# A change to a kernel

A Trainium2 kernel in raw Bass. Each change is traced through the code before it is run; then its result is given, and at the end why.

## The inputs

From the reference program:

~~~python
kernel_name = 'mk_hybrid_d1_jaxref_r8_b0eea7'
~~~

The reference program's inputs, by name, type and shape:

~~~text
L0_attn_a_x: float32 [4, 1024, 128]
L0_attn_a_Wv: float32 [128, 256]
L0_attn_a_bv: float32 [256]
L0_attn_a_Wg: float32 [128, 256]
L0_attn_a_bg: float32 [256]
L0_attn_a_Win: float32 [128, 128]
L0_attn_a_bin_: float32 [128]
L0_attn_a_Wout: float32 [256, 128]
L0_attn_a_bout: float32 [128]
L0_attn_a_g_qq: float32 [128]
L0_attn_a_b_qq: float32 [128]
L0_attn_a_g_qk: float32 [128]
L0_attn_a_b_qk: float32 [128]
L0_attn_a_g_lq: float32 [128]
L0_attn_a_b_lq: float32 [128]
L0_attn_a_g_lk: float32 [128]
L0_attn_a_b_lk: float32 [128]
L0_attn_b_q_w: float32 [16, 64, 128]
L0_attn_b_q_b: float32 [16, 1, 64]
L0_attn_b_k_w: float32 [16, 64, 128]
L0_attn_b_k_b: float32 [16, 1, 64]
L0_attn_b_v_w: float32 [16, 64, 128]
L0_attn_b_v_b: float32 [16, 1, 64]
L0_attn_b_l_w: float32 [128, 1024]
L0_attn_b_l_b: float32 [1, 128]
L0_ffn_Wr: float32 [128, 8]
L0_ffn_W1: float32 [8, 128, 512]
L0_ffn_b1: float32 [8, 512]
L0_ffn_W2: float32 [8, 512, 128]
L0_ffn_b2: float32 [8, 128]
~~~

## The kernel

This version passes the check below. Parts that the changes do not touch are left out, as marked.

~~~python
from contextlib import ExitStack
import concourse.bass as bass
from concourse import mybir
F32 = mybir.dt.float32
F32R = mybir.dt.float32r
BF16 = mybir.dt.bfloat16
U32 = mybir.dt.uint32
I32 = mybir.dt.int32
ALU = mybir.AluOpType
ACT = mybir.ActivationFunctionType
X_AXIS = mybir.AxisListType.X
P = 128
B = 4
S = 1024
T = S // P
HALF = 512
GROUP = 32
INNER = 256
EH = INNER // P
E = 8
CAP = int(S / E * 1.25)
HID = 512
HC = HID // P
SLOTS = E * CAP
ST = SLOTS // P
HEADS = 16
HD = 64
PAIRS = HEADS // 2
EPS = 1e-5
NEWTON = 3
SKIPPED = float(4 * B * SLOTS)
WQ, WQ2, WK, WV = 0, P, 2 * P, 3 * P
def bass_hybrid(nc, x, wv, bv, wg, win, wout, bout, cols_a, wr, w1, b1, w2, b2, wqkv, bqk, bvv, wl, bl, out):
    with ExitStack() as keep:
        def sb(name, shape, dt=F32, stack=keep):
            return stack.enter_context(nc.sbuf_tensor(name, shape, dt))
        def sem(name):
            return keep.enter_context(nc.semaphore(name))
        bank = keep.enter_context(nc.psum_tensor("bank", [P, 8, HALF], F32))
        xres = sb("xres", [P, B * T, P])
        xhat = sb("xhat", [P, T, P])
        xhat_r = sb("xhat_r", [P, T, P])
# ... lines 43 to 45 left out
        stats = sb("stats", [P, 2 * T, 6])
        meanvar = sb("meanvar", [P, 2 * T, 2])
        rstd = sb("rstd", [P, 2 * T])
# ... lines 49 to 54 stand in the diff
        b1_sb = sb("b1_sb", [P, E * HC])
        b2_sb = sb("b2_sb", [P, E])
        wr_sb = sb("wr_sb", [P, E])
        before = sb("before", [P, P], BF16)
        ones = sb("ones", [P, P], BF16)
        rev = sb("rev", [P, E])
        rowbase = sb("rowbase", [P, B, E])
# ... lines 62 to 68 left out
        xslots = nc.dram_tensor("xslots", [B * SLOTS, P], F32, kind="Internal").ap()
# ... lines 70 to 74 left out
        load_r = sem("load_r")
# ... lines 76 to 80 left out
        pool_step = sem("pool_step")
        dve_step = sem("dve_step")
# ... lines 83 to 88 stand in the diff
        a_feat, a_vbias, a_u, a_at = sem("a_feat"), sem("a_vbias"), sem("a_u"), sem("a_at")
# ... lines 90 to 95 stand in the diff
        f_gb = [sem("f_gb0"), sem("f_gb1")]
        c_dup = [sem("c_dup0"), sem("c_dup1")]
# ... lines 98 to 104 left out
        g_sc, g_ld, g_st, g_comb = (sem(n) for n in ("g_sc", "g_ld", "g_st", "g_comb"))
# ... lines 106 to 109 left out
        def hold(engine, s, value):
            engine.wait_ge(s, value)
            engine.sem_inc(waits, 1)
        class Steps:
            def __init__(self, engine, s):
                self.engine, self.sem, self.n = engine, s, 0
            def wait(self):
                self.engine.wait_ge(self.sem, self.n)
            def done(self, ins):
                self.n = self.n + 1
                ins.then_inc(self.sem, 1)
            def then(self, ins):
                self.done(ins)
                self.wait()
        per_row = {
            a_xproj: 2, a_gproj: 4, a_vproj: 4, a_lktr: 2, a_sq: 2, a_sl: 2, a_kv: 4, a_o: 4, a_out: 2,
            a_xs: 2, a_gs: 4, a_v: 4, a_lkt: 2, a_usq: 2, a_feat: 4, a_vbias: 4, a_u: 2, a_at: 2, a_state: T - 1,
            a_gated: 4, a_res: 2,
            f_lg: 1, f_pos: 1, f_str: 3, f_h: E, f_y: E, f_ytr: 3, f_sub: 1, f_exp: 1, f_m: 1, f_idx: 1,
# ... lines 129 to 156 stand in the diff
            xb = xres[:, bass.ds(row * T, T), :]
            v.wait_ge(la_xhat, 2 * (row + 1))
            step.done(nc.vector.tensor_tensor(xb, xb, bias[:].unsqueeze(1).to_broadcast([P, T, P]), ALU.add))
        def xT_scalar(a, row, bk):
            for h in range(2):
                c = slice(h * HALF, (h + 1) * HALF)
                a.wait_ge(la_tr, 2 * row + h + 1)
                nc.scalar.activation(xT[:, c], bank[:, bk + h, :], ACT.Copy).then_inc(la_xT, 1)
                a.wait_ge(la_xT, 2 * row + h + 1)
                nc.scalar.activation(xT_hi[:, c], xT[:, c], ACT.Copy).then_inc(la_hi, 1)
        def xT_lo_vector(v, row):
            for h in range(2):
                c = slice(h * HALF, (h + 1) * HALF)
                v.wait_ge(la_hi, 2 * row + h + 1)
                nc.vector.tensor_tensor(xT_lo[:, c], xT[:, c], xT_hi[:, c].bitcast(F32), ALU.subtract).then_inc(la_lo, 1)
# ... lines 172 to 175 left out
        def a_turn_tensor(pe, row, bk):
            for h in range(2):
                pe.wait_ge(la_xhat, 2 * row + h + 1)
                half_turned(xhat, h, bk + h).then_inc(la_tr, 1)
        def route_turn_tensor(pe, k, bk):
            for h in range(2):
                pe.wait_ge(lf_xhat, 2 * k + h + 1)
                half_turned(route_rows(k), h, bk + h).then_inc(lf_tr, 1)
        def route_turn_scalar(a, k, bk):
            for h in range(2):
                a.wait_ge(lf_tr, 2 * k + h + 1)
                nc.scalar.activation(xT_r[:, h * HALF:(h + 1) * HALF], bank[:, bk + h, :], ACT.Copy).then_inc(lf_xT, 1)
        def cols(i, n=P):
            return slice(i * n, (i + 1) * n)
        stage_f = keep
        def small(name, dt=F32):
            return sb(name, [P, T, E], dt, stack=stage_f)
        lg, ex, pr, eq, key, pr2, tmp = (small(n) for n in ("lg", "ex", "pr", "eq", "key", "pr2", "tmp"))
# ... lines 194 to 199 stand in the diff
        wtok = sb("wtok", [P, 2, T], stack=stage_f)
        wtok_ring = sb("wtok_ring", [P, B, 2 * T], stack=stage_f)
        rowf = sb("rowf", [P, 2, T], stack=stage_f)
        skip = sb("skip", [P, 2, T], stack=stage_f)
        row_g = sb("row_g", [P, 2, T], U32, stack=stage_f)
        row_ring = sb("row_ring", [P, B, 2 * T], U32, stack=stage_f)
        row_s = sb("row_s", [P, 2, T], U32, stack=stage_f)
        slots_sb = sb("slots_sb", [P, ST, P], stack=stage_f)
        xsT = sb("xsT", [P, SLOTS], stack=stage_f)
# ... lines 209 to 215 stand in the diff
        def logits_tensor(pe, k, bk):
            pe.wait_ge(lf_xT, 2 * k + 2)
# ... lines 218 to 227 stand in the diff
            ins.then_inc(f_pos, 1)
        def slots_tensor(pe, m, src, places):
            pe.wait_ge(f_ld, 16 * (m + 1))
            for bk, lo, hi in places:
                for i in range(lo, hi):
                    ins = nc.tensor.transpose(bank[:, bk, cols(i - lo)], src[:, i, :], ident[:])
                ins.then_inc(f_str, 1)
        def experts_tensor(pe, m, beside, residual=None):
# ... lines 236 to 242 left out
            def down(e):
# ... lines 244 to 246 left out
                if e >= 2:
                    pe.wait_ge(f_ya, E * m + e - 1)
# ... lines 249 to 261 left out
            beside(E)
            pe.wait_ge(f_ya, E * (m + 1))
            for bk, lo, hi in TR:
# ... lines 265 to 290 stand in the diff
                if e == E:
                    pe.wait_ge(f_ya, E * B - 1)
                    for h in range(2):
                        pe.wait_ge(m_xhat, h + 1)
                        for t in range(4):
                            ins = nc.tensor.transpose(bank[:, LN_MAIN + h, t * P:(t + 1) * P], xhat[:, 4 * h + t, :], ident[:])
                        ins.then_inc(m_tr, 1)
            return beside
        def first_norm_scalar(a):
            def beside(e):
                if e == E:
                    for h in range(2):
                        c = slice(h * HALF, (h + 1) * HALF)
                        a.wait_ge(m_tr, h + 1)
                        nc.scalar.activation(xT[:, c], bank[:, LN_MAIN + h, :], ACT.Copy).then_inc(m_xT, 1)
            return beside
        def probs_scalar(a, m):
            a.wait_ge(f_sub, m + 1)
            nc.scalar.activation(ex[:], lg[:], ACT.Exp).then_inc(f_exp, 1)
        def slots_scalar(a, m, places):
            for i, (bk, lo, hi) in enumerate(places):
                a.wait_ge(f_str, 3 * m + i + 1)
                nc.scalar.activation(xsT[:, lo * P:hi * P], bank[:, bk, 0:(hi - lo) * P], ACT.Copy).then_inc(f_xs, 1)
        def experts_scalar(a, m, beside, kept_st=None):
# ... lines 315 to 322 left out
            def answer(e):
                a.wait_ge(f_y, E * m + e + 1)
                nc.scalar.activation(yT[:, cols(e, CAP)], bank[:, 6 + e % 2, 0:CAP], ACT.Identity,
                                     bias=b2_sb[:, e:e + 1]).then_inc(f_ya, 1)
# ... lines 327 to 335 left out
            for i, (bk, lo, hi) in enumerate(TR):
                a.wait_ge(f_ytr, 3 * m + i + 1)
                nc.scalar.activation(slots_sb[:, lo:hi, :], bank[:, bk, 0:(hi - lo) * P].rearrange("p (t c) -> p t c", c=P),
                                     ACT.Copy).then_inc(f_ys, 1)
        def logits_vector(v, step, m, bk):
            v.wait_ge(f_lg, m + 1)
            logits = bank[:, bk, 0:T * E].rearrange("p (t e) -> p t e", e=E)
            step.then(nc.vector.tensor_reduce(nmax[:], logits, X_AXIS, ALU.max))
# ... lines 344 to 349 stand in the diff
            p_now = pr
            for k in range(2):
                step.then(nc.vector.tensor_reduce(ptop[:, k, :], p_now[:], X_AXIS, ALU.max))
                step.then(nc.vector.tensor_tensor(eq[:], p_now[:], over_e(ptop[:, k, :]), ALU.is_equal))
                step.then(nc.vector.tensor_tensor(key[:], eq[:], rev[:].unsqueeze(1).to_broadcast([P, T, E]), ALU.mult))
                step.then(nc.vector.tensor_reduce(rk[:], key[:], X_AXIS, ALU.max))
                step.then(nc.vector.tensor_tensor(oh[:, k], key[:], over_e(rk[:]), ALU.is_equal))
                if k == 0:
                    step.then(nc.vector.scalar_tensor_tensor(out=pr2[:], in0=oh[:, 0], scalar=-2.0, in1=pr[:],
# ... lines 359 to 383 stand in the diff
                                                wtok_ring[:, bass.ds(b, 1), :].rearrange("p a c -> p (a c)")))
            if tiles[0] == 0:
                hold(v, f_ga[k], 16 * T * m)
            if k == 1 and tiles[0] == 0:
                hold(v, f_comb, 2 * T * m + T)
            for t in tiles:
                xr = xres[:, bass.ds(b * T + t, 1), :].rearrange("p a c -> p (a c)")
                nc.vector.scalar_tensor_tensor(out=xr, in0=yg[:, k, t, :], scalar=wtok[:, k, t:t + 1], in1=xr,
                                               op0=ALU.mult, op1=ALU.add).then_inc(f_comb, 1)
# ... lines 393 to 396 left out
        def scatter(p, m):
            hold(p, f_idx, m + 1)
            for k in range(2):
                for t in range(T):
                    nc.gpsimd.indirect_dma_start(out=xslots[:, :], out_offset=bass.IndirectOffsetOnAxis(ap=row_s[:, k, t:t + 1], axis=0),
                                                 in_=route_rows(m - 1)[:, t, :], in_offset=None,
                                                 bounds_check=B * SLOTS - 1, oob_is_err=False).then_inc(f_sc, 16)
        def gather(p, step, m, b):
# ... lines 405 to 408 left out
            for k in range(2):
                for t in range(T):
                    nc.gpsimd.indirect_dma_start(out=yg[:, k, t, :], out_offset=None, in_=yslots[:, :],
                                                 in_offset=bass.IndirectOffsetOnAxis(ap=row_g[:, k, t:t + 1], axis=0),
                                                 bounds_check=B * SLOTS - 1, oob_is_err=False).then_inc(f_ga[k], 16)
        def load_slots(sp, m, b):
            hold(sp, f_st, 16 * m)
            hold(sp, f_sc, 256 * m)
            sp.dma_start(slots_sb[:], xslots[bass.ds(b * SLOTS, SLOTS), :].rearrange("(i p) c -> p i c", p=P)).then_inc(f_ld, 16)
        def store_slots(sp, m, b):
            hold(sp, f_ys, 3 * (m + 1))
            sp.dma_start(yslots[bass.ds(b * SLOTS, SLOTS), :].rearrange("(i p) c -> p i c", p=P), slots_sb[:]).then_inc(f_st, 16)
        stage_a = ExitStack()
        xhat_r1 = sb("xhat_r1", [P, T, P], stack=stage_a)
        xT_hi, xT_lo = (sb(n, [P, S], F32R, stack=stage_a) for n in ("xT_hi", "xT_lo"))
# ... lines 424 to 428 left out
        ca = sb("ca", [P, 11], stack=stage_a)
        m_quad = sb("m_quad", [P, P], stack=stage_a)
        m_lin = sb("m_lin", [P, P], stack=stage_a)
        base = sb("base", [P, S], stack=stage_a)
        qqT, qkT, lqT, lkT = (sb(n, [P, S], stack=stage_a) for n in ("qqT", "qkT", "lqT", "lkT"))
        gateT = sb("gateT", [P, EH, S], stack=stage_a)
        vact = sb("vact", [P, T, INNER], stack=stage_a)
        lk = sb("lk", [P, T, P], stack=stage_a)
# ... lines 437 to 457 stand in the diff
                    x_hi, x_lo, o = xT_hi[:, cols(h, HALF)], xT_lo[:, cols(h, HALF)], bank[:, 4 - 2 * e + h, :]
# ... lines 459 to 466 stand in the diff
                x_hi, x_lo, o = xT_hi[:, cols(t)], xT_lo[:, cols(t)], bank[:, V_BANK[t // 2], cols(t % 2, INNER)]
                nc.tensor.matmul(o, x_hi, wa_hi[:, WVA:], start=True, stop=False)
                nc.tensor.matmul(o, x_hi, wa_lo[:, WVA:], start=False, stop=False)
                ins = nc.tensor.matmul(o, x_lo, wa_hi[:, WVA:], start=False, stop=True)
# ... lines 471 to 489 stand in the diff
                                       start=True, stop=True)
# ... lines 491 to 497 stand in the diff
                if t % 4 == 3:
                    ins.then_inc(a_sl, 1)
            pe.wait_ge(a_v, 4 * r + 4)
            pe.wait_ge(a_lkt, 2 * r + 2)
            for t in range(T - 1):
                ins = nc.tensor.matmul(bank[:, KV_BANK[t], cols(t % 2, INNER)], lk[:, t, :], vact[:, t, :],
# ... lines 504 to 516 stand in the diff
                        if e == 0:
                            pe.wait_ge(a_state, 7 * r + t)
# ... lines 519 to 524 stand in the diff
                slots_tensor(pe, slots, slots_sb, TR)
            pe.wait_ge(a_gated, 4 * r + 4)
# ... lines 527 to 532 left out
            if turn:
                a_turn_tensor(pe, row + 1, LN_NEXT)
        def a_scalar(a, row, route=None, turn=False):
# ... lines 536 to 549 stand in the diff
            for h in range(2):
                a.wait_ge(a_lktr, 2 * r + h + 1)
                nc.scalar.activation(lk[:, 4 * h:4 * h + 4, :], bank[:, 4 + h, :].rearrange("p (t c) -> p t c", c=P),
                                     ACT.Copy).then_inc(a_lkt, 1)
            for h in range(2):
# ... lines 555 to 576 stand in the diff
                    out=relu_m[:, cols(h, HALF)].rearrange("p (t c) -> p t c", c=P),
                    in0=bank[:, 2 + h, :].rearrange("p (t c) -> p t c", c=P), scalar=0.0,
                    in1=m_quad[:].unsqueeze(1).to_broadcast([P, 4, P]), op0=ALU.max, op1=ALU.mult).then_inc(a_u, 1)
            for h in range(2):
                v.wait_ge(a_sl, 2 * r + h + 1)
                step.done(nc.vector.tensor_tensor(
                    attnT[:, cols(h, HALF)].rearrange("p (t c) -> p t c", c=P),
                    bank[:, h, :].rearrange("p (t c) -> p t c", c=P),
                    m_lin[:].unsqueeze(1).to_broadcast([P, 4, P]), ALU.mult))
            step.wait()
            for h in range(2):
# ... lines 588 to 595 stand in the diff
                if t == 1:
                    nc.vector.tensor_copy(state[:, t, :], kv).then_inc(a_state, 1)
# ... lines 598 to 616 stand in the diff
                nc.vector.tensor_tensor(xr, bank[:, 6 + h, :].rearrange("p (t c) -> p t c", c=P), xr, ALU.add).then_inc(a_res, 1)
            hold(v, a_res, 2 * r + 2)
# ... lines 619 to 634 left out
        PJ = (6, 7)
# ... lines 636 to 730 left out
        def qk_evac(a, pi, k, src):
# ... lines 732 to 735 left out
            dst = (kst if k < 2 else qst)[par][:, cols(k % 2, HALF)].rearrange("p (b c) -> p b c", c=HALF // 2)
            c, scale = ((2, 1.0), (2, 1.0), (0, HD ** -0.5), (1, HD ** -0.5))[k]
# ... lines 738 to 854 left out
        def chunk_piece(pe, g, r, first, q):
# ... lines 856 to 874 left out
            elif kind == "pos":
                pos = bank[:, bk, 0:T * E].rearrange("p (t e) -> p t e", e=E)
# ... lines 877 to 896 left out
        def chunk_scalar(a, g):
            b = g // STEPS
            n, kind, i = CHUNK[g]
            src = bank[:, PJ[1], :]
# ... lines 901 to 926 left out
        def row_of(b, t):
            return xres[:, b * T + t, :]
        def stats_vector(v, step, c0, b, tiles):
            for t in tiles:
                step.done(nc.vector.bn_stats(stats[:, c0 + t, :], row_of(b, t)))
        def aggr_vector(v, step, c0):
            step.wait()
            for t in range(T):
                ins = nc.vector.bn_aggr(meanvar[:, c0 + t, :], stats[:, c0 + t, :])
            step.done(ins)
        def newton_vector(v, step, c0, rounds, first):
            c = slice(c0, c0 + T)
            y, z = rstd[:, c], newton[:, c]
            step.wait()
            if first:
                step.then(nc.vector.tensor_scalar(varp[:, c], meanvar[:, c, 1], EPS, None, ALU.add))
                step.done(nc.vector.tensor_scalar(half_var[:, c], varp[:, c], -0.5, None, ALU.mult))
                step.then(nc.vector.tensor_scalar(z.bitcast(I32), varp[:, c].bitcast(I32), 1, None, ALU.arith_shift_right))
                step.then(nc.vector.tensor_tensor(y.bitcast(I32), magic[:, c], z.bitcast(I32), ALU.subtract))
            for _ in range(rounds):
                step.then(nc.vector.tensor_tensor(z, y, y, ALU.mult))
                step.then(nc.vector.tensor_tensor(z, z, half_var[:, c], ALU.mult))
                step.then(nc.vector.scalar_tensor_tensor(out=y, in0=z, scalar=1.5, in1=y, op0=ALU.add, op1=ALU.mult))
        def xhat_vector(v, c0, b, xh, half, done):
            for t in range(4 * half, 4 * half + 4):
                c = c0 + t
                ins = nc.vector.tensor_scalar(xh[:, t, :], row_of(b, t), meanvar[:, c, 0:1], rstd[:, c:c + 1], ALU.subtract, ALU.mult)
            ins.then_inc(done, 1)
        def c_norm_vector(v, step, b, piece):
            c0 = T
# ... lines 957 to 974 left out
        def f_norm_vector(v, step, b, piece):
            fb, c0 = (b - 1) % B, 0
# ... lines 977 to 1044 left out
        def first_combine_vector(v, step, fb, k, tiles):
# ... lines 1046 to 1050 left out
            src = yg if fb == 1 else yg2
# ... lines 1052 to 1232 left out
        def c_sync(sp):
            k_swap(sp, 0)
            for g in range(LAST + 1):
# ... lines 1236 to 1239 left out
                slots = slice(fb * SLOTS, (fb + 1) * SLOTS)
# ... lines 1241 to 1304 left out
        SPREAD = [(0, 0, 4), (1, 4, 8), (5, 8, ST)]
# ... lines 1306 to 1312 left out
        def spread_vector(v, step, m, b):
            v.wait_ge(f_pos, m + 1)
            pos = bank[:, 1, 0:T * E].rearrange("p (t e) -> p t e", e=E)
# ... lines 1316 to 1320 left out
            for t in range(T):
                nc.vector.tensor_tensor(oh_t[t][:], slot_no[:].unsqueeze(1).to_broadcast([P, E, CAP]),
                                        place[:, t, :].unsqueeze(2).to_broadcast([P, E, CAP]), ALU.is_equal).then_inc(t_oh, 1)
# ... lines 1324 to 1330 left out
            nc.vector.tensor_copy(row_ring[:, b, :], rowf[:].rearrange("p k t -> p (k t)")).then_inc(f_idx, 1)
# ... lines 1332 to 1342 left out
        def last_norm_tensor(pe):
            def beside(e):
                if e == 2:
                    route_turn_tensor(pe, B - 1, LN_ROUTE)
                if e == 3:
                    logits_tensor(pe, B - 1, LN_ROUTE)
                if e == 6:
                    positions(pe, B)
            return beside
        def last_norm_scalar(a):
            def beside(e):
                if e == 2:
                    route_turn_scalar(a, B - 1, LN_ROUTE)
                if e == 3:
                    probs_scalar(a, B)
            return beside
        def gather_last(p):
# ... lines 1360 to 1362 left out
            for h in range(2):
                for t in range(4 * h, 4 * h + 4):
                    for k in range(2):
                        c = k * T + t
                        nc.gpsimd.indirect_dma_start(out=yg[:, k, t, :], out_offset=None, in_=yslots[:, :],
                                                     in_offset=bass.IndirectOffsetOnAxis(ap=row_ring[:, B - 1, c:c + 1], axis=0),
                                                     bounds_check=B * SLOTS - 1, oob_is_err=False).then_inc(f_ga[h], 16)
        def combine_last(v):
            for h in range(2):
                v.wait_ge(f_ga[h], 16 * T * (B - 1))
                for k in range(2):
                    if k == 1:
                        v.wait_ge(f_comb, 2 * T * B + T * h + 4)
                    for t in range(4 * h, 4 * h + 4):
                        c = k * T + t
                        nc.vector.scalar_tensor_tensor(out=row_of(B - 1, t), in0=yg[:, k, t, :], scalar=wtok_ring[:, B - 1, c:c + 1],
                                                       in1=row_of(B - 1, t), op0=ALU.mult, op1=ALU.add).then_inc(f_comb, 1)
# ... lines 1380 to 1382 left out
        def _(sp):
            xv = x.rearrange("(t p) c -> p t c", p=P)
            sp.dma_start(xres[:, 0:T, :], xv[:, 0:T, :]).then_inc(load_x0, 16)
            for dst, src in ((wa_sb[:, 0:P], win), (wa_sb[:, WG:WVA], wg), (wa_sb[:, WVA:], wv), (ca[:], cols_a)):
                sp.dma_start(dst, src).then_inc(load_a, 16)
# ... lines 1388 to 1391 left out
            sp.dma_start(wr_sb[:], wr).then_inc(load_r, 16)
# ... lines 1393 to 1396 left out
            sp.wait_ge(zeroed, ZEROED)
            sp.dma_start(w1_sb[:], w1.rearrange("e p h -> p e h")).then_inc(load_f, 16)
            sp.dma_start(w2_sb[:], w2.rearrange("e (c p) n -> p e c n", p=P)).then_inc(load_f, 16)
            sp.dma_start(wqkv_sb[:], wqkv).then_inc(load_c, 16)
# ... lines 1401 to 1411 stand in the diff
            store_slots(sp, B, B - 2)
            hold(sp, g_comb, 2 * T * B)
# ... lines 1414 to 1422 left out
        def _(p):
# ... lines 1424 to 1435 left out
            step.wait()
# ... lines 1437 to 1450 left out
            p.wait_ge(load_a, 112)
            for slots, i in [(d, i) for d in (xslots, yslots) for i in range(B * ST // T)]:
# ... lines 1453 to 1458 stand in the diff
            split_last(p)
            c_gather(p, B, range(2))
            gather_last(p)
        @block.scalar
        def _(a):
            a.wait_ge(consts, 1)
            xT_scalar(a, 0, LN_MAIN)
# ... lines 1466 to 1478 stand in the diff
            slots_scalar(a, B, TR[:2] + [(0, *TR[2][1:])])
            experts_scalar(a, B, last_norm_scalar(a))
            slots_scalar(a, B + 1, SPREAD)
            experts_scalar(a, B + 1, lambda e: None, 16 * (B + 1))
        @block.vector
        def _(v):
# ... lines 1485 to 1512 stand in the diff
            for k in range(2):
                f_combine_vector(v, step, B, k, range(T))
            combine_last(v)
        @block.tensor
        def _(pe):
# ... lines 1518 to 1531 stand in the diff
            spread_tensor(pe, B)
            experts_tensor(pe, B + 1, lambda e: None)
ZEROED = 2 * 16 * (B * ST // T)
# ... lines 1535 to 1565 left out
~~~

## The check

Each version is built for the chip and then run in the instruction-level simulator with its race detector on. The run must end, and the outputs must be finite and agree with the reference within bounds. A version can fail by a data race, a semaphore race, a deadlock, NaN or inf, wrong values, a read of memory that it has not written, or a refusal by the build. The simulator fills memory that was never written with NaN and refuses most reads of bytes that still belong to an earlier tile. The race detector takes semaphore waits and drains, with what follows from them, as order. Queue order serves between TensorE's matmuls and transposes, except in the row-tile case below; on another engine it does not order a compute instruction's write after an earlier compute instruction's read, whatever the distance. It also counts as data races, when nothing orders them, two engines on one PSUM bank and 32-partition quadrant, reads included; two matmuls from different row tiles of one tiling mode into one bank and quadrant; and two Pool instructions in which different Q7 cores both read or both write the same 16 partitions, the cores being counted from each operand's start partition. A wait on an engine's compute instruction covers its earlier compute instructions. Most reads of SBUF or PSUM bytes last written under another tensor's name are refused, padding included.

## Change 1, to the kernel above

~~~diff
--- before.py
+++ after.py
@@ -49,6 +49,7 @@
         half_var = sb("half_var", [P, 2 * T])
         varp = sb("varp", [P, 2 * T])
         newton = sb("newton", [P, 2 * T])
+        shift = sb("shift", [P, 2 * T])
         magic = sb("magic", [P, 2 * T], I32)
         w1_sb = sb("w1_sb", [P, E, HID])
         w2_sb = sb("w2_sb", [P, E, HC, P])
@@ -83,6 +84,7 @@
         zeroed = sem("zeroed")
         la_xhat, la_tr, la_xT, la_hi, la_lo = (sem(n) for n in ("la_xhat", "la_tr", "la_xT", "la_hi", "la_lo"))
         lf_xhat, lf_tr, lf_xT = (sem(n) for n in ("lf_xhat", "lf_tr", "lf_xT"))
+        la_rstd, lf_rstd = sem("la_rstd"), sem("lf_rstd")
         a_xproj, a_gproj, a_vproj, a_lktr = sem("a_xproj"), sem("a_gproj"), sem("a_vproj"), sem("a_lktr")
         a_sq, a_sl, a_kv, a_o, a_out = sem("a_sq"), sem("a_sl"), sem("a_kv"), sem("a_o"), sem("a_out")
         a_xs, a_gs, a_v, a_lkt, a_usq = sem("a_xs"), sem("a_gs"), sem("a_v"), sem("a_lkt"), sem("a_usq")
@@ -90,6 +92,7 @@
         a_state, a_gated, a_res = sem("a_state"), sem("a_gated"), sem("a_res")
         f_lg, f_pos, f_str, f_h, f_y, f_ytr = (sem(n) for n in ("f_lg", "f_pos", "f_str", "f_h", "f_y", "f_ytr"))
         f_sub, f_exp, f_m, f_idx = sem("f_sub"), sem("f_exp"), sem("f_m"), sem("f_idx")
+        f_kept = sem("f_kept")
         f_xs, f_ha, f_ya, f_ys = (sem(n) for n in ("f_xs", "f_ha", "f_ya", "f_ys"))
         f_sc, f_ld, f_st, f_comb = (sem(n) for n in ("f_sc", "f_ld", "f_st", "f_comb"))
         f_ga = [sem("f_ga0"), sem("f_ga1")]
@@ -129,28 +132,46 @@
             f_xs: 3, f_ha: E, f_ya: E, f_ys: 3, f_ld: 16, f_st: 16, f_comb: 2 * T,
         }
         LN_ROUTE, LN_MAIN, LN_NEXT, LN_BESIDE = 0, 5, 2, 4
-        def a_norm_vector(v, step, row, part):
-            if part == 0:
-                stats_vector(v, step, T, row, range(T))
-                aggr_vector(v, step, T)
-                return
+        def shift_vector(v, step, c0, done):
+            c = slice(c0, c0 + T)
+            step.wait()
+            nc.vector.scalar_tensor_tensor(out=shift[:, c], in0=meanvar[:, c, 0], scalar=-1.0, in1=rstd[:, c],
+                                           op0=ALU.mult, op1=ALU.mult).then_inc(done, 1)
+        def a_rstd_vector(v, step, row):
+            if row > 1:
+                v.wait_ge(la_xhat, 2 * row)
             newton_vector(v, step, T, NEWTON, True)
-            if row > 0:
-                v.wait_ge(la_tr, 2 * row)
+            shift_vector(v, step, T, la_rstd)
+        def route_rstd_vector(v, step, k):
+            if k > 0:
+                v.wait_ge(lf_xhat, 2 * k)
+            newton_vector(v, step, 0, NEWTON, True)
+            shift_vector(v, step, 0, lf_rstd)
+        def xhat_scalar(c0, b, xh, half, done):
+            for t in range(4 * half, 4 * half + 4):
+                c = c0 + t
+                ins = nc.scalar.activation(xh[:, t, :], row_of(b, t), ACT.Identity, bias=shift[:, c:c + 1], scale=rstd[:, c:c + 1])
+            ins.then_inc(done, 1)
+        def a_rows_scalar(a, row, half):
+            a.wait_ge(la_rstd, row)
+            a.wait_ge(la_tr, 2 * row)
+            xhat_scalar(T, row, xhat, half, la_xhat)
+        def route_norm_scalar(a, k):
+            a.wait_ge(lf_rstd, k + 1)
+            if k == 0:
+                a.wait_ge(zeroed, ZEROED)
+            elif k == 2:
+                a.wait_ge(f_sc, 256 * 2)
             for half in range(2):
-                xhat_vector(v, T, row, xhat, half, la_xhat)
-        def route_norm_vector(v, step, k):
+                xhat_scalar(0, k, route_rows(k), half, lf_xhat)
+        def last_norm_vector(v, step):
+            k = B - 1
             stats_vector(v, step, 0, k, range(T))
             aggr_vector(v, step, 0)
             newton_vector(v, step, 0, NEWTON, True)
-            if k == 0:
-                v.wait_ge(zeroed, ZEROED)
-            elif k == 2:
-                v.wait_ge(f_sc, 256)
-            elif k == B - 1:
-                v.wait_ge(g_sc, 256 * B)
+            v.wait_ge(g_sc, 256 * B)
             for half in range(2):
-                xhat_vector(v, 0, k, route_rows(k), half, lf_xhat)
+                xhat_vector(v, 0, k, xhat_r, half, lf_xhat)
         def route_rows(k):
             return xhat_r1 if k == 1 else xhat_r
         def bias_vector(v, step, row, bias):
@@ -194,6 +215,7 @@
         oh, oh_row, oh_kept = (sb(n, [P, 2, T, E], stack=stage_f) for n in ("oh", "oh_row", "oh_kept"))
         chosen = small("chosen", BF16)
         rowmat, keepmat = small("rowmat"), small("keepmat")
+        halves_4, halves_2 = (sb(f"halves_{n}", [P, 2 * T, n], stack=stage_f) for n in (4, 2))
         nmax, rsum, rinv, rk = (sb(n, [P, T], stack=stage_f) for n in ("nmax", "rsum", "rinv", "rk"))
         ptop = sb("ptop", [P, 2, T], stack=stage_f)
         kept = sb("kept", [P, 2, T], stack=stage_f)
@@ -209,7 +231,7 @@
         hT = sb("hT", [P, 2, HC, CAP], stack=stage_f)
         yT = sb("yT", [P, SLOTS], stack=stage_f)
         yg = sb("yg", [P, 2, T, P], stack=stage_f)
-        THIRD_A, THIRD_C = 4, 1
+        POS_A, POS_F = (5, HALF - T * E), (1, 0)
         TR = [(2, 0, 4), (3, 4, 8), (4, 8, ST)]
         def over_e(t):
             return t.unsqueeze(2).to_broadcast([P, T, E])
@@ -218,10 +240,12 @@
             for t in range(T):
                 ins = nc.tensor.matmul(bank[:, bk, t * E:(t + 1) * E], xT_r[:, cols(t)], wr_sb[:], start=True, stop=True)
             ins.then_inc(f_lg, 1)
-        def positions(pe, m):
+        def positions(pe, m, at):
             pe.wait_ge(f_m, m + 1)
-            pos = bank[:, 1, 0:T * E].rearrange("p (t e) -> p t e", e=E)
-            nc.tensor.matmul(bank[:, 1, 0:T * E], before[:], chosen[:].rearrange("p t e -> p (t e)"), start=True, stop=False)
+            bk, c = at
+            flat = bank[:, bk, c:c + T * E]
+            pos = flat.rearrange("p (t e) -> p t e", e=E)
+            nc.tensor.matmul(flat, before[:], chosen[:].rearrange("p t e -> p (t e)"), start=True, stop=False)
             for t in range(T - 1):
                 ins = nc.tensor.matmul(pos[:, t + 1:T, :], ones[:], chosen[:, t:t + 1, :].to_broadcast([P, T - 1 - t, E]),
                                        start=False, stop=(t == T - 2))
@@ -265,26 +289,10 @@
                 for i in range(lo, hi):
                     ins = nc.tensor.transpose(bank[:, bk, cols(i - lo)], yT[:, cols(i)], ident[:])
                 ins.then_inc(f_ytr, 1)
-        def between_tensor(pe):
+        def third_places_tensor(pe):
             def beside(e):
-                if e == 4:
-                    route_turn_tensor(pe, 2, LN_ROUTE)
-                if e == 5:
-                    logits_tensor(pe, 2, LN_ROUTE)
-                if e == 7:
-                    positions(pe, 3)
-                if e == E:
-                    pe.wait_ge(f_ya, 2 * E - 1)
-                    a_turn_tensor(pe, 3, LN_MAIN)
-            return beside
-        def between_scalar(a):
-            def beside(e):
-                if e == 4:
-                    route_turn_scalar(a, 2, LN_ROUTE)
-                if e == 5:
-                    probs_scalar(a, 3)
-                if e == E:
-                    xT_scalar(a, 3, LN_MAIN)
+                if e == 3:
+                    positions(pe, 3, POS_F)
             return beside
         def first_norm_tensor(pe):
             def beside(e):
@@ -344,6 +352,8 @@
             nc.vector.tensor_tensor(lg[:], logits, over_e(nmax[:]), ALU.subtract).then_inc(f_sub, 1)
         def choose_vector(v, step, m):
             v.wait_ge(f_exp, m + 1)
+            if m > 1:
+                v.wait_ge(f_idx, m)
             step.then(nc.vector.tensor_reduce(rsum[:], ex[:], X_AXIS, ALU.add))
             step.then(nc.vector.reciprocal(rinv[:], rsum[:]))
             step.then(nc.vector.tensor_tensor(pr[:], ex[:], over_e(rinv[:]), ALU.mult))
@@ -359,25 +369,37 @@
                                                              op0=ALU.mult, op1=ALU.add))
                     p_now = pr2
             nc.vector.tensor_tensor(chosen[:], oh[:, 0], oh[:, 1], ALU.add).then_inc(f_m, 1)
-        def place_vector(v, step, m, b):
+        def over_experts_gpsimd(step, dst, src, n, op):
+            a, b = halves_4[:, 0:n, :], halves_2[:, 0:n, :]
+            step.then(nc.gpsimd.tensor_tensor(a, src[:, :, 0:4], src[:, :, 4:8], op))
+            step.then(nc.gpsimd.tensor_tensor(b, a[:, :, 0:2], a[:, :, 2:4], op))
+            step.then(nc.gpsimd.tensor_tensor(dst.unsqueeze(2), b[:, :, 0:1], b[:, :, 1:2], op))
+        def kept_vector(v, step, m, at):
             v.wait_ge(f_pos, m + 1)
-            pos = bank[:, 1, 0:T * E].rearrange("p (t e) -> p t e", e=E)
+            if m > 1:
+                v.wait_ge(f_idx, m)
+            bk, c = at
+            pos = bank[:, bk, c:c + T * E].rearrange("p (t e) -> p t e", e=E)
             step.done(nc.vector.tensor_scalar(keepmat[:], pos, float(CAP), None, ALU.is_lt))
-            step.then(nc.vector.tensor_scalar(tmp[:], pos, float(CAP - 1), None, ALU.min))
-            step.then(nc.vector.tensor_tensor(rowmat[:], tmp[:],
-                                              rowbase[:, bass.ds(b, 1), :].to_broadcast([P, T, E]), ALU.add))
-            step.done(nc.vector.tensor_tensor(oh_row[:], oh[:], rowmat[:].unsqueeze(1).to_broadcast([P, 2, T, E]), ALU.mult))
-            step.then(nc.vector.tensor_tensor(oh_kept[:], oh[:], keepmat[:].unsqueeze(1).to_broadcast([P, 2, T, E]), ALU.mult))
-            step.done(nc.vector.tensor_reduce(rowf[:], oh_row[:], X_AXIS, ALU.add))
-            step.then(nc.vector.tensor_reduce(kept[:], oh_kept[:], X_AXIS, ALU.add))
-            step.done(nc.vector.tensor_copy(row_ring[:, bass.ds(b, 1), :].rearrange("p a c -> p (a c)"),
-                                            rowf[:].rearrange("p k t -> p (k t)")))
-            step.then(nc.vector.tensor_scalar(skip[:], kept[:], -SKIPPED, SKIPPED, ALU.mult, ALU.add))
-            step.done(nc.vector.tensor_tensor(wtok_ring[:, bass.ds(b, 1), :].rearrange("p a c -> p (a c)"),
-                                              ptop[:].rearrange("p k t -> p (k t)"), kept[:].rearrange("p k t -> p (k t)"), ALU.mult))
+            nc.vector.tensor_scalar(tmp[:], pos, float(CAP - 1), None, ALU.min).then_inc(f_kept, 1)
+        def place_gpsimd(p, step, m):
+            b = m - 1
+            p.wait_ge(f_kept, m)
+            step.then(nc.gpsimd.tensor_tensor(rowmat[:], tmp[:], rowbase[:, b:b + 1, :].to_broadcast([P, T, E]), ALU.add))
+            for k in range(2):
+                step.done(nc.gpsimd.tensor_tensor(oh_row[:, k], oh[:, k], rowmat[:], ALU.mult))
+                step.done(nc.gpsimd.tensor_tensor(oh_kept[:, k], oh[:, k], keepmat[:], ALU.mult))
+            step.wait()
+            over_experts_gpsimd(step, rowf[:].rearrange("p k t -> p (k t)"), oh_row[:].rearrange("p k t e -> p (k t) e"), 2 * T, ALU.add)
+            over_experts_gpsimd(step, kept[:].rearrange("p k t -> p (k t)"), oh_kept[:].rearrange("p k t e -> p (k t) e"), 2 * T, ALU.add)
+            step.done(nc.gpsimd.tensor_copy(row_ring[:, b, :], rowf[:].rearrange("p k t -> p (k t)")))
+            step.done(nc.gpsimd.tensor_scalar(skip[:], kept[:], -SKIPPED, SKIPPED, ALU.mult, ALU.add))
+            step.done(nc.gpsimd.tensor_tensor(wtok_ring[:, b, :], ptop[:].rearrange("p k t -> p (k t)"),
+                                              kept[:].rearrange("p k t -> p (k t)"), ALU.mult))
+            step.wait()
             if m > 1:
-                v.wait_ge(f_sc, 256 * (m - 1))
-            nc.vector.tensor_tensor(row_s[:], rowf[:], skip[:], ALU.add).then_inc(f_idx, 1)
+                p.wait_ge(f_sc, 256 * m)
+            nc.gpsimd.tensor_tensor(row_s[:], rowf[:], skip[:], ALU.add).then_inc(f_idx, 1)
         def combine_tiles(v, step, m, b, k, tiles):
             if k == 0 and tiles[0] == 0:
                 step.then(nc.vector.tensor_copy(wtok[:].rearrange("p k t -> p (k t)"),
@@ -437,21 +459,18 @@
         relu_m = sb("relu_m", [P, S], stack=stage_a)
         attnT = sb("attnT", [P, S], stack=stage_a)
         state = sb("state", [P, T, INNER], stack=stage_a)
-        V_BANK = [0, 1, 6, 7]
+        V_BANK = [6, 7, 0, 1]
         KV_BANK = [6, 6, 7, 7, 4, 4, 5]
-        slots2 = vact[:].rearrange("p t c -> p (t c)")[:, 0:SLOTS].rearrange("p (i c) -> p i c", c=P)
-        def a_tensor(pe, row, route=None, turn=False, slots=None):
+        slots2, slots3 = (buf[:].rearrange("p t c -> p (t c)")[:, 0:SLOTS].rearrange("p (i c) -> p i c", c=P) for buf in (vact, state))
+        def a_tensor(pe, row, route=None, places=None, turn=False, slots=None):
             r = row + 1
-            pe.wait_ge(a_res, 2 * r)
             for h in range(2):
                 pe.wait_ge(la_hi, 2 * row + h + 1)
-                x_hi, x_lo, o = xT_hi[:, cols(h, HALF)], xT_lo[:, cols(h, HALF)], bank[:, 7 - h, :]
+                x_hi, x_lo, o = xT_hi[:, cols(h, HALF)], xT_lo[:, cols(h, HALF)], bank[:, 1 - h, :]
                 nc.tensor.matmul(o, wa_hi[:, 0:P], x_hi, start=True, stop=False)
                 nc.tensor.matmul(o, wa_lo[:, 0:P], x_hi, start=False, stop=False)
                 pe.wait_ge(la_lo, 2 * row + h + 1)
                 nc.tensor.matmul(o, wa_hi[:, 0:P], x_lo, start=False, stop=True).then_inc(a_xproj, 1)
-            if row == 3:
-                pe.wait_ge(f_ys, 6)
             for e in range(EH):
                 c = slice(WG + e * P, WG + (e + 1) * P)
                 for h in range(2):
@@ -459,8 +478,7 @@
                     nc.tensor.matmul(o, wa_hi[:, c], x_hi, start=True, stop=False)
                     nc.tensor.matmul(o, wa_lo[:, c], x_hi, start=False, stop=False)
                     nc.tensor.matmul(o, wa_hi[:, c], x_lo, start=False, stop=True).then_inc(a_gproj, 1)
-            if row == 3:
-                pe.wait_ge(f_idx, 4)
+            pe.wait_ge(a_res, 2 * r)
             for t in range(T):
                 if t == 4:
                     pe.wait_ge(a_xs, 2 * r + 2)
@@ -471,19 +489,12 @@
                 if t % 2:
                     ins.then_inc(a_vproj, 1)
             pe.wait_ge(a_gs, 4 * r + 2)
-            if route is not None:
-                route_turn_tensor(pe, route, LN_BESIDE)
-                pe.wait_ge(a_gs, 4 * r + 4)
-                pe.wait_ge(load_r, 16)
-                logits_tensor(pe, route, 3)
             pe.wait_ge(a_feat, 4 * r + 1)
             for t in range(T):
                 ins = nc.tensor.transpose(bank[:, 4 + t // 4, cols(t % 4)], lkT[:, cols(t)], ident[:])
                 if t % 4 == 3:
                     ins.then_inc(a_lktr, 1)
             pe.wait_ge(a_gs, 4 * r + 4)
-            if route is not None:
-                pe.wait_ge(f_sub, route + 2)
             pe.wait_ge(a_feat, 4 * r + 3)
             for t in range(T):
                 ins = nc.tensor.matmul(bank[:, 2 + t // 4, cols(t % 4)], qkT[:, cols(t)], qqT[:, cols(t)],
@@ -491,7 +502,7 @@
                 if t % 4 == 3:
                     ins.then_inc(a_sq, 1)
             pe.wait_ge(a_feat, 4 * r + 4)
-            pe.wait_ge(a_vbias, 4 * r + 2)
+            pe.wait_ge(a_vbias, 4 * r + 4)
             for t in range(T):
                 ins = nc.tensor.matmul(bank[:, t // 4, cols(t % 4)], lkT[:, cols(t)], lqT[:, cols(t)],
                                        start=True, stop=True)
@@ -504,13 +515,11 @@
                                        start=True, stop=True)
                 if t % 2 or t == T - 2:
                     ins.then_inc(a_kv, 1)
+            if places is not None:
+                positions(pe, places + 1, POS_A)
             pe.wait_ge(a_at, 2 * r + 2)
-            if route is not None:
-                positions(pe, route + 1)
             for e in range(EH):
                 for t in range(T):
-                    if e == 1 and t == 4 and route is not None:
-                        pe.wait_ge(f_idx, route + 2)
                     o = bank[:, (2 if e == 0 else 0) + t // 4, cols(t % 4)]
                     ins = nc.tensor.matmul(o, vact[:, t, cols(e)], attnT[:, cols(t)], start=True, stop=(t == 0))
                     if t > 0:
@@ -519,6 +528,13 @@
                         ins = nc.tensor.matmul(o, state[:, t, cols(e)], lqT[:, cols(t)], start=False, stop=True)
                     if t % 4 == 3:
                         ins.then_inc(a_o, 1)
+                if e == 0 and places is not None:
+                    pe.wait_ge(f_kept, places + 1)
+                if e == 0 and route is not None:
+                    route_turn_tensor(pe, route, LN_BESIDE)
+            if route is not None:
+                pe.wait_ge(load_r, 16)
+                logits_tensor(pe, route, 5)
             if slots is not None:
                 pe.wait_ge(a_state, 7 * (r + 1))
                 pe.wait_ge(a_gated, 4 * r + 2)
@@ -536,14 +552,12 @@
             r = row + 1
             for h in range(2):
                 a.wait_ge(a_xproj, 2 * r + h + 1)
-                nc.scalar.activation(base[:, cols(h, HALF)], bank[:, 7 - h, :], ACT.Silu, bias=ca[:, 2:3]).then_inc(a_xs, 1)
+                nc.scalar.activation(base[:, cols(h, HALF)], bank[:, 1 - h, :], ACT.Silu, bias=ca[:, 2:3]).then_inc(a_xs, 1)
             for e in range(EH):
                 for h in range(2):
                     a.wait_ge(a_gproj, 4 * r + 2 * e + h + 1)
                     nc.scalar.activation(gateT[:, e, cols(h, HALF)], bank[:, 4 - 2 * e + h, :], ACT.Silu,
                                          bias=ca[:, e:e + 1]).then_inc(a_gs, 1)
-            if route is not None:
-                route_turn_scalar(a, route, LN_BESIDE)
             for k in range(4):
                 a.wait_ge(a_vbias, 4 * r + k + 1)
                 nc.scalar.activation(vact[:, 2 * k:2 * k + 2, :], vact[:, 2 * k:2 * k + 2, :], ACT.Silu).then_inc(a_v, 1)
@@ -555,22 +569,31 @@
                 a.wait_ge(a_u, 2 * r + h + 1)
                 nc.scalar.activation(relu_m[:, cols(h, HALF)], relu_m[:, cols(h, HALF)], ACT.Square).then_inc(a_usq, 1)
             if route is not None:
+                route_norm_scalar(a, route)
+                route_turn_scalar(a, route, LN_BESIDE)
+            if turn:
+                a_rows_scalar(a, row + 1, 0)
+            if route is not None:
                 probs_scalar(a, route + 1)
             if turn:
+                a_rows_scalar(a, row + 1, 1)
                 xT_scalar(a, row + 1, LN_NEXT)
-        def a_vector(v, step, row, route=None, norm=True):
+        def a_vector(v, step, row, route=None, places=None, norm=True):
             r, b = row + 1, row
             xT_lo_vector(v, row)
             bias_vector(v, step, row, bout_sb)
+            if route is not None:
+                stats_vector(v, step, 0, route, range(T))
+                aggr_vector(v, step, 0)
             v.wait_ge(a_xs, 2 * r + 2)
             for dst, c in ((lkT, 9), (qkT, 5), (qqT, 3), (lqT, 7)):
                 nc.vector.tensor_scalar(dst[:], base[:], ca[:, c:c + 1], ca[:, c + 1:c + 2], ALU.mult, ALU.add).then_inc(a_feat, 1)
-            if route is not None:
-                logits_vector(v, step, route + 1, 3)
             for k in range(4):
                 v.wait_ge(a_vproj, 4 * r + k + 1)
                 nc.vector.tensor_tensor(vact[:, 2 * k:2 * k + 2, :], bank[:, V_BANK[k], :].rearrange("p (t c) -> p t c", c=INNER),
                                         bv_sb[:].unsqueeze(1).to_broadcast([P, 2, INNER]), ALU.add).then_inc(a_vbias, 1)
+            if route is not None:
+                route_rstd_vector(v, step, route)
             for h in range(2):
                 v.wait_ge(a_sq, 2 * r + h + 1)
                 nc.vector.scalar_tensor_tensor(
@@ -588,8 +611,8 @@
                 v.wait_ge(a_usq, 2 * r + h + 1)
                 nc.vector.tensor_tensor(attnT[:, cols(h, HALF)], relu_m[:, cols(h, HALF)], attnT[:, cols(h, HALF)],
                                         ALU.add).then_inc(a_at, 1)
-            if route is not None:
-                choose_vector(v, step, route + 1)
+            if places is not None:
+                kept_vector(v, step, places + 1, POS_A)
             for t in range(1, T):
                 v.wait_ge(a_kv, 4 * r + (t + 1) // 2)
                 kv = bank[:, KV_BANK[t - 1], cols((t - 1) % 2, INNER)]
@@ -598,19 +621,21 @@
                 else:
                     v.wait_ge(a_state, 7 * r + t - 1)
                     nc.vector.tensor_tensor(state[:, t, :], kv, state[:, t - 1, :], ALU.add).then_inc(a_state, 1)
-            if route is not None:
-                place_vector(v, step, route + 1, route)
             for e in range(EH):
                 if e == 1 and norm:
                     if row == 0:
                         v.wait_ge(load_x, 16)
-                    a_norm_vector(v, step, row + 1, 0)
+                    stats_vector(v, step, T, row + 1, range(T))
+                    aggr_vector(v, step, T)
                 for h in range(2):
                     v.wait_ge(a_o, 4 * r + 2 * e + h + 1)
                     nc.vector.tensor_tensor(gateT[:, e, cols(h, HALF)], bank[:, (2 if e == 0 else 0) + h, :],
                                             gateT[:, e, cols(h, HALF)], ALU.mult).then_inc(a_gated, 1)
             if norm:
-                a_norm_vector(v, step, row + 1, 1)
+                a_rstd_vector(v, step, row + 1)
+            if route is not None:
+                logits_vector(v, step, route + 1, 5)
+                choose_vector(v, step, route + 1)
             for h in range(2):
                 v.wait_ge(a_out, 2 * r + h + 1)
                 xr = xres[:, bass.ds(b * T + 4 * h, 4), :]
@@ -1401,11 +1426,13 @@
             sp.dma_start(bqk_sb[:], bqk).then_inc(load_c, 16)
             sp.dma_start(bvv_sb[:], bvv.partition_broadcast(P)).then_inc(load_c, 16)
             load_slots(sp, 1, 0)
-            store_slots(sp, 1, 0)
-            load_slots(sp, 2, 1)
-            hold(sp, f_sc, 256 * 3)
             hold(sp, a_res, 2 * (B + 1))
-            sp.dma_start(slots2, xslots[2 * SLOTS:3 * SLOTS, :].rearrange("(i p) c -> p i c", p=P)).then_inc(f_ld, 16)
+            for m, dst in ((2, slots2), (3, slots3)):
+                if m == 3:
+                    store_slots(sp, 1, 0)
+                hold(sp, f_sc, 256 * (m + 1))
+                hold(sp, f_ld, 16 * m)
+                sp.dma_start(dst, xslots[(m - 1) * SLOTS:m * SLOTS, :].rearrange("(i p) c -> p i c", p=P)).then_inc(f_ld, 16)
             store_slots(sp, 2, 1)
             store_slots(sp, 3, 2)
             c_sync(sp)
@@ -1453,6 +1480,7 @@
                 nc.gpsimd.dma_start(slots[i * S:(i + 1) * S, :].rearrange("(t p) c -> p t c", p=P), xhat_r[:]).then_inc(zeroed, 16)
             p.wait_ge(zeroed, ZEROED)
             for m in range(1, B):
+                place_gpsimd(p, step, m)
                 scatter(p, m)
             gather(p, step, 1, 0)
             c_gpsimd(p)
@@ -1466,13 +1494,13 @@
             a.wait_ge(load_a, 112)
             a_scalar(a, 0, None, True)
             a_scalar(a, 1, 0, True)
-            a_scalar(a, 2, 1)
+            a_scalar(a, 2, 1, True)
+            a_scalar(a, 3, 2)
             a.wait_ge(load_f, 96)
             slots_scalar(a, 1, TR)
-            experts_scalar(a, 1, between_scalar(a))
-            a_scalar(a, 3)
-            slots_scalar(a, 2, TR)
-            experts_scalar(a, 2, lambda e: None)
+            experts_scalar(a, 1, lambda e: None)
+            slots_scalar(a, 2, SPREAD)
+            experts_scalar(a, 2, lambda e: None, 16 * 2)
             slots_scalar(a, 3, SPREAD)
             experts_scalar(a, 3, first_norm_scalar(a), 16 * 3)
             c_scalar(a)
@@ -1485,28 +1513,26 @@
             v.wait_ge(magic_set, 1)
             v.wait_ge(load_x0, 16)
             step = Steps(v, dve_step)
-            for part in range(2):
-                a_norm_vector(v, step, 0, part)
+            stats_vector(v, step, T, 0, range(T))
+            aggr_vector(v, step, T)
+            newton_vector(v, step, T, NEWTON, True)
+            for half in range(2):
+                xhat_vector(v, T, 0, xhat, half, la_xhat)
             v.wait_ge(consts, 1)
             v.wait_ge(load_a, 112)
             step.then(nc.vector.tensor_copy(wa_hi[:], wa_sb[:]))
             nc.vector.tensor_tensor(wa_lo[:], wa_sb[:], wa_hi[:].bitcast(F32), ALU.subtract).then_inc(a_split, 1)
             a_vector(v, step, 0)
-            route_norm_vector(v, step, 0)
             a_vector(v, step, 1, 0)
-            route_norm_vector(v, step, 1)
-            a_vector(v, step, 2, 1)
-            route_norm_vector(v, step, 2)
-            logits_vector(v, step, 3, LN_ROUTE)
-            choose_vector(v, step, 3)
-            place_vector(v, step, 3, 2)
-            a_vector(v, step, 3, None, False)
+            a_vector(v, step, 2, 1, 0)
+            a_vector(v, step, 3, 2, 1, False)
+            kept_vector(v, step, 3, POS_F)
             combine_vector(v, step, 1, 0)
             v.wait_ge(la_tr, 2 * B)
             for piece in range(7):
                 c_norm_vector(v, step, 0, piece)
             c_vector(v, step)
-            route_norm_vector(v, step, B - 1)
+            last_norm_vector(v, step)
             logits_vector(v, step, B, LN_ROUTE)
             choose_vector(v, step, B)
             spread_vector(v, step, B, B - 1)
@@ -1518,14 +1544,17 @@
             pe.wait_ge(consts, 1)
             a_turn_tensor(pe, 0, LN_MAIN)
             pe.wait_ge(a_split, 1)
-            a_tensor(pe, 0, None, True)
-            a_tensor(pe, 1, 0, True)
-            a_tensor(pe, 2, 1, False, 1)
+            a_tensor(pe, 0, turn=True)
+            a_tensor(pe, 1, 0, turn=True)
+            a_tensor(pe, 2, 1, 0, turn=True)
+            a_tensor(pe, 3, 2, 1, slots=1)
             pe.wait_ge(load_f, 96)
-            experts_tensor(pe, 1, between_tensor(pe), (a_res, 8))
-            a_tensor(pe, 3, None, False, 2)
-            experts_tensor(pe, 2, lambda e: None, (a_res, 10))
-            slots_tensor(pe, 3, slots2, SPREAD)
+            pe.wait_ge(f_sub, 4)
+            experts_tensor(pe, 1, third_places_tensor(pe), (a_res, 10))
+            pe.wait_ge(f_kept, 3)
+            slots_tensor(pe, 2, slots2, SPREAD)
+            experts_tensor(pe, 2, lambda e: None)
+            slots_tensor(pe, 3, slots3, SPREAD)
             experts_tensor(pe, 3, first_norm_tensor(pe))
             c_tensor(pe)
             experts_tensor(pe, B, last_norm_tensor(pe), (c_res, 2 * NPAIRS))
~~~

### Trace

1. The diff, hunk by hunk.
 - `shift` [P,2T] added; semaphores `la_rstd`, `lf_rstd`, `f_kept` added.
 - Normalisation of rows 1 to 3 and routes 0 to 2 moves to ScalarE, with `shift` as bias and `rstd` as scale. `route_norm_scalar` waits `f_sc` 512 for k == 2, where the old value was 256.
 - `halves_4`, `halves_2` added; `positions` takes a bank and column, `POS_A` = (5, 448) and `POS_F` = (1, 0).
 - `between_*` replaced by `third_places_tensor`.
 - `choose_vector` gains a `f_idx` wait. `place_vector` splits into `kept_vector` (DVE) and `place_gpsimd` (Pool), which waits `f_sc` at `256 * m`, where the old value was `256 * (m - 1)`.
 - `a_tensor`, `a_scalar`, `a_vector`: xproj to banks 1 and 0, `V_BANK` reordered, route work moved to the tail, places one row later; `slots3` aliases `state`.
 - SP loads slots 2 and 3 behind `f_sc` at `256 * (m + 1)`; Pool calls `place_gpsimd` before `scatter`; the row schedule changes.

2. `shift` and `rstd`. Newton ends in `step.then`, and `shift_vector` waits again, then increments `la_rstd`. ScalarE for row 1 waits `la_rstd` 1 and `la_tr` 2. Can row 2 overwrite `rstd[:, T:2T]` early? `a_rstd_vector(2)` waits `la_xhat` 4, which is two halves for each of rows 0 and 1. For row 1 the earlier readers are DVE's own; `bias_vector` of row 0 waits `la_xhat` 2 first. Row 3 waits 6. Closed.

3. Route statistics. Route k rewrites `rstd[:, 0:T]` after `lf_xhat` 2k, which is ScalarE's count for routes 0 to k-1. `meanvar[:, 0:T]` is rewritten after the previous `logits_vector`, whose `f_lg` wait follows `lf_xT`, `lf_tr`, `lf_xhat` and `lf_rstd` in a chain. No overlap is left there.

4. `xres` against ScalarE reads. Row 2's bias add waits `la_xhat` 6, so all eight ScalarE reads of that row are done. For route 0 in row 1, `hold(v, a_res, 2 * r + 2)` precedes the statistics, and `lf_rstd` carries that order to ScalarE.

5. Bank 5. The last kv block, t = 6, takes columns 0:256 of bank 5; positions take 448:512. Could PE write positions while DVE reads kv from bank 5? DVE waits `f_pos` in `kept_vector` before its kv loop, so its kv reads come afterwards. `route_turn_tensor` into banks 4 and 5 comes after the e == 0 loop has waited `a_state` up to 7r+7 and after `f_kept`. The next row's gate projection into bank 5 follows PE's wait on `la_lo`, an increment DVE issues after its logits reads. Both collisions are ordered away.

6. Bank 0 and 1 for the early xproj: PE waits `a_gated` 4r+4 before leaving the previous row, so DVE's bank reads for e = 1 are complete. `vproj` keeps the `a_res` wait ahead of banks 6 and 7.

7. Pool operands. `tmp`, `oh`, `keepmat`, `ptop`, `rowbase` are SBUF and all start at partition 0, so each Q7 core stays on its own 16 partitions; PSUM is not read by Pool, as the Trainium skill's page "GPSIMD Engine Reference" requires. `f_kept` starts at 0 (it is not in `per_row`) and gains one per m, so `p.wait_ge(f_kept, m)` matches.

8. Starting values. `f_idx: 1`, `f_ld: 16`, `f_st: 16` stand in `per_row`, and waits such as `hold(p, f_idx, m + 1)` and `f_ld, 16 * (m + 1)` show that these semaphores begin with one row's worth. `f_sc` is not in the printed dictionary. What does it start from? In the passing kernel `load_slots(sp, 1, 0)` holds `f_sc` at 256 before reading scatter 1's rows out of `xslots`. With a head start of 256 that hold would be met before any scatter, and the load would race with it. The old `hold(sp, f_sc, 256 * 3)` before the third load, and the old 256 before reusing `xhat_r` at k == 2, agree as well. So `f_sc` starts at 0, and scatter m completes at exactly 256m: 2 × 8 DMAs × 16.

9. The Pool loop by hand.
 - m = 1: `place_gpsimd` waits `f_kept` 1; `if m > 1` is false, so `row_s` is written and `f_idx` becomes 2. `scatter(p, 1)` holds `f_idx` 2 and issues 16 DMAs; `f_sc` climbs to 256.
 - m = 2: after `f_kept` 2 the row arithmetic runs, then `p.wait_ge(f_sc, 256 * m)` asks for 512. The increments that would take `f_sc` from 256 to 512 belong to `scatter(p, 2)`, which is later on the same Pool queue.
 
 Could another engine supply them? The printed scatters on `f_sc` are issued only by Pool's `scatter`, and everything later on Pool is behind this wait. The old value, 256(m-1) = 256, was the count already reached. Pool therefore stops for good at m = 2.

10. What hangs with it. ScalarE in `a_scalar(a, 3, 2)` reaches `route_norm_scalar(a, 2)` and waits `f_sc` 512, likewise never met. Then `lf_xhat` stays at 4, and PE's `route_turn_tensor(pe, 2, 4)` waits for 5. SP waits for `a_res` 10, and would in any case ask `f_sc` for 768 and then 1024, though the three scatters give only 768. DVE waits in row 3 for PE output that does not arrive. Each new `f_sc` number is one batch above what its place needs.

11. Could a different fault come before the stop? Steps 2 to 7 found ordered accesses for rows 0 to 2. `slots2` and `slots3` in `vact` and `state` are written only behind SP's `a_res` 10 hold, past the hang. Added SBUF is about 0.9 KiB per partition for the two halves buffers plus 64 bytes for `shift`, and the total cannot be formed from the printed lines.

12. Weighing. The only fault found is the Pool wait for 512 ahead of the scatter that produces it. It does not depend on timing and is met on every schedule. The forecast is a deadlock, seen first at `place_gpsimd(p, step, 2)`. What remains uncertain is an unprinted head start for `f_sc`, which the old load wait speaks against.

Verdict before the run: it deadlocks (chance of passing: 6 in 100).

### Result

The version was refused by the build.

~~~text
AssertionError: tensor_tensor on nc.gpsimd: an integer add needs in0, in1 and out of one dtype, got dt.float32, dt.float32 and dt.uint32 (neuron-cc: NCC_EBIR028 "Integer TensorTensor operation add requires matching dtypes for all operands"); convert first, or use nc.vector.tensor_tensor
  line 1592, in kernel: bass_hybrid(nc, **args, out=result)
  line 1449, in bass_hybrid: @block.gpsimd
  line 1483, in _: place_gpsimd(p, step, m)
  line 402, in place_gpsimd: nc.gpsimd.tensor_tensor(row_s[:], rowf[:], skip[:], ALU.add).then_inc(f_idx, 1)
~~~

## Trying a fix

The message refuses a Pool add with inputs dt.float32, dt.float32 and output dt.uint32: `rowf` and `skip` are F32, `row_s` is U32. The change moved this add from `nc.vector` to `nc.gpsimd`. A repair needs an F32 sum, ordered before a separate conversion; `skip` can hold the sum, and `tensor_copy` converts, as the accepted `row_ring` line does. Behind the refusal stand two more faults. `positions` gained the parameter `at`, but `last_norm_tensor` still calls `positions(pe, B)`; `spread_vector` reads bank 1 from column 0, which is `POS_F`. Step 9's deadlock remains as well, and the same extra 256 stands in `route_norm_scalar` and SP's loads. The needed counts are `256 * (m - 1)` to reuse `row_s`, 256 to reuse `xhat_r`, and `256 * m` to load batch m.

~~~diff
--- before.py
+++ after.py
@@ -162,5 +162,5 @@
                 a.wait_ge(zeroed, ZEROED)
             elif k == 2:
-                a.wait_ge(f_sc, 256 * 2)
+                a.wait_ge(f_sc, 256)
             for half in range(2):
                 xhat_scalar(0, k, route_rows(k), half, lf_xhat)
@@ -399,6 +399,7 @@
             step.wait()
             if m > 1:
-                p.wait_ge(f_sc, 256 * m)
-            nc.gpsimd.tensor_tensor(row_s[:], rowf[:], skip[:], ALU.add).then_inc(f_idx, 1)
+                p.wait_ge(f_sc, 256 * (m - 1))
+            step.then(nc.gpsimd.tensor_tensor(skip[:], rowf[:], skip[:], ALU.add))
+            nc.gpsimd.tensor_copy(row_s[:], skip[:]).then_inc(f_idx, 1)
         def combine_tiles(v, step, m, b, k, tiles):
             if k == 0 and tiles[0] == 0:
@@ -1373,5 +1374,5 @@
                     logits_tensor(pe, B - 1, LN_ROUTE)
                 if e == 6:
-                    positions(pe, B)
+                    positions(pe, B, POS_F)
             return beside
         def last_norm_scalar(a):
@@ -1431,5 +1432,5 @@
                 if m == 3:
                     store_slots(sp, 1, 0)
-                hold(sp, f_sc, 256 * (m + 1))
+                hold(sp, f_sc, 256 * m)
                 hold(sp, f_ld, 16 * m)
                 sp.dma_start(dst, xslots[(m - 1) * SLOTS:m * SLOTS, :].rearrange("(i p) c -> p i c", p=P)).then_inc(f_ld, 16)
~~~

The add is now all F32, `step.then` orders it before the copy, and `f_idx` still marks `row_s` complete. The row numbers are small integers, so conversion is exact. Each later scatter follows the `f_sc` count of the earlier one, so the lowered waits count only what they need. `POS_F` restores the place that `spread_vector` reads. No memory is added. The risk is a head start of `f_sc` in left-out lines or a race that the refusal hid; passing is more likely than not. Chance of passing: 66 in 100.

The patched version passed the check.

The run confirms the four hunks together; no run tested one alone, and the patched version was not run on a chip. The patch cures the fault for the check: the sum is fp32 and the conversion is separate. Pool keeps the new arithmetic. The `f_sc` wait still stands before the add, although the copy into `row_s` is what needs it. The try says that a repair needs an F32 sum; that is too strict, since the message names two ways: convert first, or use `nc.vector.tensor_tensor`.

## Why change 1 failed

The deciding rule comes from the message: on Pool, this add into a uint32 output counts as an integer add, and `in0`, `in1` and `out` must share one dtype. The Trainium skill's page "GPSIMD Engine Reference" describes an exact integer add when all three share one 32-bit integer dtype. Before the change the same line stood in `place_vector` on VectorE, where the build accepted it.

On a chip. The build refuses this version, so no program exists and nothing reaches a chip.

The trace in hindsight. Step 7 went wrong. It listed `tmp`, `oh`, `keepmat`, `ptop` and `rowbase`, checked memory and start partition, and left out the output `row_s` and every dtype. The declaration `row_s = sb("row_s", [P, 2, T], U32, stack=stage_f)`, beside F32 `rowf` and `skip`, showed an fp32 add into uint32 newly moved to Pool.

No step visited `last_norm_tensor`, whose call of `positions` lacks the new argument. That is a second build failure by the code, not shown by a run; the patched version supplies `POS_F`.

Step 11 is miscounted: `halves_4` takes 256 bytes per partition and `halves_2` 128, so 384 with both, not 0.9 KiB; `shift` adds 64.

The deadlock of steps 8 to 10 is sound as arithmetic if `f_sc` starts at 0, which step 8 infers and no printed line sets, but the version that has it was never simulated, because the build refused it. The patched version waits for `256 * (m - 1)` there and ends. Steps 11 and 12 found no fault ahead of the deadlock and forecast it, because the refusal that comes first was missed.

To carry over. When an elementwise instruction moves from VectorE to Pool, write down the dtype of every operand, the output included, from its declaration; an integer add on Pool needs one dtype for both inputs and the output, so a Pool add of fp32 inputs into a uint32 tile is refused. When a helper gains a required parameter, look up every remaining caller.
